# A change to a kernel

A Trainium2 kernel in raw Bass. Each change is traced through the code before it is run; then its result is given, and at the end why.

## The inputs

From the reference program:

~~~python
kernel_name = 'mk_xattn_ffn_d1_seqx_r4_77ce2e'
~~~

The reference program's inputs, by name, type and shape:

~~~text
x: float32 [16, 128, 512]
ctx_1024: float32 [16, 128, 256]
L0_xattn_Wq: float32 [512, 512]
L0_xattn_bq: float32 [512]
L0_xattn_Wk: float32 [256, 512]
L0_xattn_bk: float32 [512]
L0_xattn_Wv: float32 [256, 512]
L0_xattn_bv: float32 [512]
L0_xattn_Wkv_dca: float32 [256, 1024]
L0_xattn_bkv_dca: float32 [1024]
L0_xattn_qn_w: float32 [32]
L0_xattn_qn_b: float32 [32]
L0_xattn_kn_w: float32 [32]
L0_xattn_kn_b: float32 [32]
L0_xattn_kn_dca_w: float32 [32]
L0_xattn_kn_dca_b: float32 [32]
L0_xattn_Wo: float32 [512, 512]
L0_xattn_bo: float32 [512]
L0_ffn_kernel: float32 [512, 512]
L0_ffn_bias: float32 [512]
~~~

## The kernel

This version passes the check below. Parts that the changes do not touch are left out, as marked.

~~~python
from contextlib import ExitStack
import numpy as np
import concourse.bass as bass
from concourse import mybir
FP32 = mybir.dt.float32
FP32R = mybir.dt.float32r
FP16 = mybir.dt.float16
BF16 = mybir.dt.bfloat16
I32 = mybir.dt.int32
ALU = mybir.AluOpType
ACT = mybir.ActivationFunctionType
AX = mybir.AxisListType
class Batch:
    def __init__(self, const, reg=None):
        self.const, self.reg = const, reg
        self.parity = const % 2
    def back(self, n):
        return Batch(self.const - n, self.reg)
    def has(self, n):
        return self.reg is not None or self.const >= n
    def first(self):
        return self.reg is None and self.const == 0
    def second(self):
        return self.reg is None and self.const == 1
    def index(self):
        return self.const if self.reg is None else self.reg * 2 + self.const
# ... lines 27 to 31 left out
    def __init__(self, sem, per_batch=1, step=1):
        self.sem, self.n, self.step = sem, per_batch, step
    def of(self, batch, k=None):
        k = self.n if k is None else k
        return self.sem, batch.scaled(self.n * self.step, k * self.step)
class ParitySignal:
    def __init__(self, sems, step=16):
        self.sems, self.step = sems, step
    def sem(self, batch):
# ... lines 41 to 48 stand in the diff
    MAIN = ctx.shape[1] - DCA
    H = 16
    HD = D // H
    P = 128
    XC, YC = D // P, CD // P
    G = 4
    HG = H // G
    VW = 2 * HD + 2
# ... lines 57 to 62 left out
    with ExitStack() as stack:
        def sb(name, shape, dt=FP32):
            return stack.enter_context(nc.sbuf_tensor(name, shape, dt))
        def signal(name, per_batch=1, step=1):
            return Signal(stack.enter_context(nc.semaphore(name)), per_batch, step)
        def parity_signal(name, step=16):
            return ParitySignal([stack.enter_context(nc.semaphore(f"{name}{p}")) for p in range(2)], step)
        bank = [stack.enter_context(nc.psum_tensor(f"bank{i}", [P, 512], FP32)) for i in range(8)]
        ident = sb("ident", [P, P])
        identb = sb("identb", [P, P], BF16)
        wq_raw = sb("wq_raw", [P, XC, D])
# ... lines 74 to 80 left out
        head_mean = sb("head_mean", [P, 4, XC, H])
        prob_store = sb("prob_store", [P, 2, D])
        bias_heads, bias_mean = sb("bias_heads", [3 * H, HD]), sb("bias_mean", [3 * H, 1])
# ... lines 84 to 90 stand in the diff
        top = sb("top", [P, 4])
        pow2 = sb("pow2", [P, 2], I32)
        pow2_inv = sb("pow2_inv", [P, 2])
# ... lines 94 to 101 stand in the diff
        fk_raw = sb("fk_raw", [P, XC, D])
# ... lines 103 to 108 left out
        y_dca = sb("y_dca", [P, 2, CD])
        y_dcaT = sb("y_dcaT", [P, 2, YC, P])
# ... lines 111 to 122 stand in the diff
        q_sq, k_sq, q_n, k_n = (spent[1][:, i] for i in range(4))
# ... lines 124 to 132 left out
        q_raw = sb("q_raw", [P, 2, D])
# ... lines 134 to 137 left out
        q_hi, q_lo = sb("q_hi", [P, XC, P], FP16), sb("q_lo", [P, XC, P], FP16)
        k_hi, k_lo = sb("k_hi", [P, XC, P], FP16), sb("k_lo", [P, XC, P], FP16)
# ... lines 140 to 146 left out
        rden = sb("rden", [P, 2, HG, 2])
        seg_out = sb("seg_out", [P, 2, HG, 2, HD])
        fk_abs, fk_mag = prob_store[:, 0], seg_out[:].rearrange("p a h s d -> p (a h s d)")
# ... lines 150 to 159 stand in the diff
        idents_made, tiles_made, sel_made = signal("idents_made"), signal("tiles_made"), signal("sel_made")
# ... lines 161 to 163 left out
        wd_centred, wkv_centred, wq_centred = signal("wd_centred"), signal("wkv_centred"), signal("wq_centred")
        kvdca_ready, kvdca_copied = signal("kvdca_ready"), signal("kvdca_copied")
        wkhi_ready, wqhi_ready, wvhi_ready, wohi_ready = (
            signal(n) for n in ("wkhi_ready", "wqhi_ready", "wvhi_ready", "wohi_ready"))
# ... lines 168 to 174 stand in the diff
        dcahi_ready, dcalo_ready = signal("dcahi_ready"), signal("dcalo_ready")
# ... lines 176 to 178 left out
        fcols_ready, fwide_ready = signal("fcols_ready"), signal("fwide_ready")
# ... lines 180 to 193 stand in the diff
        kraw_ready, qraw_ready, vaug_ready = signal("kraw_ready"), signal("qraw_ready"), signal("vaug_ready")
# ... lines 195 to 200 left out
        qn_ready, kn_ready = signal("qn_ready"), signal("kn_ready")
        qhi_ready, khi_ready = signal("qhi_ready"), signal("khi_ready")
        qlo_ready, klo_ready = signal("qlo_ready"), signal("klo_ready")
# ... lines 204 to 216 left out
        fT_ready, fintT_ready, ffn_ready = signal("fT_ready"), signal("fintT_ready"), signal("ffn_ready")
        z_ready, zs_ready = signal("z_ready"), signal("zs_ready")
        yscale_steps = signal("yscale_steps", 3)
        yrnd_ready, u_ready, result_ready = signal("yrnd_ready"), signal("u_ready"), signal("result_ready")
        stored = signal("stored", 1, 16)
# ... lines 222 to 227 stand in the diff
        def half_chunks(t, half):
# ... lines 229 to 241 left out
        def run(engine, step, setup=None):
# ... lines 243 to 248 left out
        def _(sp):
            def load(into, dst, src):
                sp.dma_start(dst, src).then_inc(into.sem, 16)
            def row(v, n=P):
# ... lines 253 to 273 stand in the diff
                load(bias_split_ready, bias_split[part:part + 1].rearrange("a b (h d) -> a (b h) d", d=HD),
                     bias_parts[:, part])
            load(fk_in, fk_raw[:], chunked(ffn_kernel))
            load(wo_in, wo_raw[:], chunked(Wo))
# ... lines 278 to 282 left out
            def flat(t):
                return t.rearrange("p c n -> p (c n)")
            def store(E):
                sp.wait_ge(*result_ready.of(E))
                sp.dma_start(out[E.index()], result).then_inc(stored.sem, 16)
# ... lines 288 to 297 stand in the diff
                    k_to, q_to = k_stack[:, N.parity], q_stack[:, N.parity]
                    def spread(part, to, slots, landed):
                        for slot in slots:
                            sp.dma_start(to[HD * slot:HD * (slot + 1)].rearrange("d g c n -> d g (c n)"),
                                         flat(part[:])).then_inc(landed.sem(N), 16)
# ... lines 303 to 360 left out
        def _(pool):
# ... lines 362 to 366 left out
            for t in idents:
# ... lines 368 to 373 stand in the diff
            g.memset(v_aug[:], 0.0).then_inc(pool_steps.sem, 1)
            g.memset(minus_half[:], -0.5).then_inc(tiles_made.sem, 1)
# ... lines 376 to 381 left out
            g.memset(v_aug[0:MAIN, :, :, 2 * HD + 1:VW], 0.0).then_inc(tiles_made.sem, 1)
            g.memset(v_aug[0:MAIN, :, :, 2 * HD:2 * HD + 1], 1.0).then_inc(tiles_made.sem, 1)
            def blocks(t):
                return t.rearrange("p (c n) -> p c n", n=P)
            def setup_selected():
# ... lines 387 to 396 stand in the diff
                for n in range(2):
                    g.tensor_tensor(value_half(wv_lo[:], n), value_heads(n), value_half(wv_hi[:].bitcast(FP32), n),
                                    ALU.subtract).then_inc(wvlo_ready.sem, 1)
            def step(L, A, N, Bt, C, D):
# ... lines 401 to 414 left out
                def low(lo, n, hi, n_ready, hi_ready, put, done, keys):
                    pool.wait_ge(*n_ready.of(N))
                    pool.wait_ge(*hi_ready.of(N))
                    if N.has(1):
                        pool.wait_ge(*put.of(N.back(1)))
                    g.tensor_tensor(lo[:, :, 0:keys], blocks(n)[:, :, 0:keys], hi[:, :, 0:keys], ALU.subtract
                                    ).then_inc(done.sem, 1)
# ... lines 422 to 430 left out
                def combine(gr):
                    pool.wait_ge(*seg_ready.of(Bt, gr + 1))
                    if Bt.has(1):
# ... lines 434 to 442 stand in the diff
                        pool.wait_ge(fkscale_ready.sem, 1)
                    g.tensor_tensor(f_z, f_z, fk_scale[:], ALU.mult).then_inc(zs_ready.sem, 1)
                if N is not None:
                    if N.first():
# ... lines 447 to 451 left out
                        dca_columns(k_lo, kdca_lo)
                        dca_low(1)
                        pool.wait_ge(dcalo_ready.sem, 2)
                    else:
# ... lines 456 to 462 stand in the diff
                    if D.has(1):
                        pool.wait_ge(*u_ready.of(D.back(1)))
                    g.tensor_scalar(f_yr, f_y, f_small[:, 13:14], ROUND, ALU.mult, ALU.add
# ... lines 466 to 483 left out
                if L is not None:
                    p = L.parity
# ... lines 486 to 498 stand in the diff
            run(pool, step, {-2: setup_selected})
        @block.scalar
        def _(act):
            s = nc.scalar
            def copy(dst, src):
                return s.activation(dst, src, ACT.Copy)
            def load(into, dst, src):
                act.dma_start(dst, src).then_inc(into.sem, 16)
# ... lines 507 to 515 left out
            def setup_keys():
                for n in range(2):
                    act.wait_ge(wkv_centred.sem, n + 1)
                    copy(value_half(wk_hi[:], n), key_heads(n)).then_inc(wkhi_ready.sem, 1)
# ... lines 520 to 534 stand in the diff
                    copy(sel[:, :, lo:hi], sel_rows[:].rearrange("p (h s) -> p h s", s=2)[:, :, seg:seg + 1]
                         .to_broadcast([P, H, hi - lo])).then_inc(sel_made.sem, 1)
            def setup_columns():
                act.wait_ge(fk_in.sem, 16)
                for c in range(2):
                    s.activation(prob_store[:, c], fk_raw[:, c], ACT.Abs).then_inc(fkmag_ready.sem, 1)
            def setup_columns_left():
                act.wait_ge(fkpair_ready.sem, 1)
                for c, into in ((2, prob_store[:, 1]), (3, fk_mag)):
                    s.activation(into, fk_raw[:, c], ACT.Abs).then_inc(fkmag_ready.sem, 1)
# ... lines 545 to 574 left out
            def step(L, A, N, Bt, C, D):
                def rsqrt(ln_at, exp_at, src, sig_in, ln_sig, exp_sig, batch, k):
# ... lines 577 to 579 left out
                    s.activation(exp_at, ln_at, ACT.Exp, scale=-0.5).then_inc(exp_sig.sem, 1)
                def token_statistics():
                    p = L.parity
                    act.wait_ge(*x_loaded.of(L))
# ... lines 584 to 596 stand in the diff
                                 ).then_inc(ln1_steps.sem, 1)
# ... lines 598 to 607 left out
                def flat(t):
                    return t.rearrange("p c n -> p (c n)")
# ... lines 610 to 629 left out
                def high(hi, n, n_ready, keys, put, done):
                    act.wait_ge(*n_ready.of(N))
                    if N.has(1):
                        act.wait_ge(*put.of(N.back(1)))
                    copy(hi[:, :, 0:keys], n.rearrange("p (c n) -> p c n", n=P)[:, :, 0:keys]).then_inc(done.sem, 1)
                if N is not None:
# ... lines 636 to 639 left out
                    act.wait_ge(*v_ready.of(N))
                    if N.has(2):
                        act.wait_ge(*pv_ready.of(N.back(2)))
# ... lines 643 to 676 stand in the diff
                            act.wait_ge(bias_made.sem, 2 - n)
                            copy(bias_full[:, n], made[:, :]).then_inc(bias_copied.sem, 1)
# ... lines 679 to 694 left out
                if C is not None and not final(C):
# ... lines 696 to 698 left out
                    s.activation(f_int[:], f_rnd, ACT.Identity, bias=minus_round[:, 0:1]).then_inc(fint_ready.sem, 1)
                if Bt is not None:
                    expo(3)
                if C is not None:
# ... lines 703 to 709 stand in the diff
                        act.wait_ge(*qss_ready.of(A.back(1)))
                    s.activation(q_sq, q_raw[:, A.parity], ACT.Square).then_inc(qsq_ready.sem, 1)
# ... lines 712 to 741 left out
        def _(dve):
            v = nc.vector
            count = [0]
            def link(ins):
                count[0] += 1
                ins.then_inc(dve_steps.sem, 1)
                dve.wait_ge(dve_steps.sem, count[0])
# ... lines 749 to 778 left out
            def setup_biases():
# ... lines 780 to 783 left out
                for part in range(3):
                    cast = v.tensor_copy(bias_parts[:, part], bias_heads[:])
                    if part < 2:
                        link(cast)
                        link(v.tensor_tensor(bias_heads[:], bias_heads[:], bias_parts[:, part], ALU.subtract))
# ... lines 789 to 795 stand in the diff
                                            ALU.mult, ALU.add))
                link(v.tensor_tensor(top[:, 1:2], top[:, 1:2], top[:, 2:3], ALU.max))
                link(v.tensor_scalar(top[:, 0:2], top[:, 0:2], TINY, None, ALU.max))
                link(v.tensor_scalar(pow2[:], top[:, 0:2].bitcast(I32), EXPONENT, None, ALU.bitwise_and))
# ... lines 800 to 809 left out
            def setup_queries():
                dve.wait_ge(wd_in.sem, 16)
                centre(wd_raw[:, :, 0].rearrange("p c (h d) -> p c h d", d=HD), head_mean[:, 0, 0:YC], wd_centred)
                dve.wait_ge(wq_in.sem, 16)
                centre(wq_raw[:].rearrange("p c (h d) -> p c h d", d=HD), head_mean[:, 3], wq_centred, 2)
            def setup_squares():
                dve.wait_ge(dcasq_ready.sem, 1)
                link(v.tensor_reduce(dca_ss[:], dca_sq[:].rearrange("p j (h d) -> p j h d", d=HD), AX.X, ALU.add))
# ... lines 818 to 830 stand in the diff
                link(newton(1, dca_small[:, 0], dca_small[:, 2], dca_small[:, 3]))
                link(newton(2, dca_small[:, 3], dca_small[:, 2], dca_small[:, 4]))
                link(newton(3, dca_small[:, 4], dca_small[:, 2], dca_small[:, 5]))
# ... lines 834 to 839 left out
            def setup_columns():
                dve.wait_ge(fkmag_ready.sem, 4)
                link(v.tensor_tensor(fk_abs, prob_store[:, 0], prob_store[:, 1], ALU.max))
                v.tensor_tensor(fk_abs, prob_store[:, 0], fk_mag, ALU.max).then_inc(fkabs_ready.sem, 1)
# ... lines 844 to 884 left out
            def step(L, A, N, Bt, C, D):
# ... lines 886 to 906 left out
                def flat(t):
                    return t.rearrange("p c n -> p (c n)")
                def low_part(lo, hi, src, hi_ready, lo_used, batch, done):
                    dve.wait_ge(*hi_ready.of(batch))
                    if batch.has(1):
                        dve.wait_ge(*lo_used.of(batch.back(1)))
                    v.tensor_tensor(flat(lo[:]), src, flat(hi[:]).bitcast(FP32), ALU.subtract).then_inc(done.sem, 1)
# ... lines 914 to 920 left out
                def biased_keys():
# ... lines 922 to 927 left out
                    v.tensor_tensor(k_raw[0:MAIN, A.parity], bank[3][0:MAIN, :], bias_full[0:MAIN, 1], ALU.add
# ... lines 929 to 941 stand in the diff
                    if N.has(1):
                        dve.wait_ge(*qstack_in.of(N.back(1)))
                    v.tensor_tensor(flat(q_lo[:]), q_n, flat(q_hi[:]), ALU.subtract).then_inc(qlo_ready.sem, 1)
# ... lines 945 to 981 left out
                if N is not None and not N.second():
# ... lines 983 to 986 left out
                    if N.first():
                        setup_dca(1)
# ... lines 989 to 1000 stand in the diff
                if Bt is not None:
# ... lines 1002 to 1004 left out
                    v.tensor_copy(max_parts[:, 0:2 * H], flat(neg_max[:])).then_inc(maxhi_ready.sem, 1)
# ... lines 1006 to 1013 stand in the diff
# ... lines 1014 to 1133 left out
        def _(pe):
# ... lines 1135 to 1145 left out
            def setup_transposed():
                pe.wait_ge(dca_in.sem, 16 * 2)
                for j in range(2):
                    for c in range(YC):
                        last = tr(bank[7][:, P * (YC * j + c):P * (YC * j + c + 1)], y_dca[:, j, P * c:P * (c + 1)],
                                  ident[:])
                last.then_inc(ydcaT_ready.sem, 1)
# ... lines 1153 to 1159 left out
            def setup_values():
                pe.wait_ge(out_bias_ready.sem, 1)
                for j in range(2):
                    if j:
                        pe.wait_ge(*kn_ready.of(Batch(0)))
                    for c in range(YC):
                        last = mm(bank[7 - j][:, :], y_dcaT[:, j, c, :], wd_raw[:, c, 1, :], start=c == 0, stop=c == YC - 1)
                    last.then_inc(kvdca_ready.sem, 1)
            def setup_biases():
                pe.wait_ge(bias_split_ready.sem, 48)
# ... lines 1170 to 1182 stand in the diff
                    last = tr(bank[4 + j][:, P * c:P * (c + 1)], dca_t[:, j, P * c:P * (c + 1)], ident[:])
# ... lines 1184 to 1189 stand in the diff
            def setup_scales():
                pe.wait_ge(fcols_ready.sem, 1)
                for n in range(2):
                    for c in range(XC):
                        last = tr(bank[n][:, P * c:P * (c + 1)],
# ... lines 1195 to 1204 left out
            def step(L, A, N, Bt, C, D):
# ... lines 1206 to 1224 left out
                def weigh(gr):
# ... lines 1226 to 1238 left out
                    for h in range(HG):
                        last = mm(bank[6 + gr % 2][:, VW * h:VW * (h + 1)], probs[:, gr % 2, h],
                                  v_aug[:, Bt.parity, HG * gr + h], start=True, stop=True)
                    last.then_inc(pv_ready.sem, 1)
                if Bt is not None:
                    if Bt.first():
# ... lines 1245 to 1268 stand in the diff
                if C is not None:
                    if C.first():
                        pe.wait_ge(wolo_ready.sem, 1)
                    if final(C):
                        pe.wait_ge(*vaug_ready.of(C))
                        for half in range(2):
                            pe.wait_ge(tailhi_ready.sem, half + 1)
                            pe.wait_ge(taillo_ready.sem, half + 1)
                            done = split_product(bank[3][:, :], cT_hi, cT_lo, wo_hi, wo_lo,
# ... lines 1278 to 1284 left out
                if N is not None:
# ... lines 1286 to 1295 left out
                    for c in range(XC):
                        last = tr(bank[2][:, P * c:P * (c + 1)], q_t[:, P * c:P * (c + 1)], ident[:])
                    last.then_inc(qT_ready.sem, 1)
                    if N.first():
                        setup_dca(1)
# ... lines 1301 to 1312 stand in the diff
                        pe.wait_ge(tiles_made.sem, 5)
                    pe.wait_ge(*yhi_ready.of(A))
                    pe.wait_ge(*ylo_ready.of(A))
                    if N is not None:
                        pe.wait_ge(*vaug_ready.of(N))
                    split_product(bank[3][0:MAIN, :], yT_hi, yT_lo, wk_hi, wk_lo, range(YC), MAIN).then_inc(k_ready.sem, 1)
# ... lines 1319 to 1325 stand in the diff
                    pe.wait_ge(*xhi_ready.of(A))
                    pe.wait_ge(*xlo_ready.of(A))
                    if N is not None:
                        pe.wait_ge(*qn_ready.of(N))
# ... lines 1330 to 1355 left out
                if Bt is not None:
# ... lines 1357 to 1364 stand in the diff
                if Bt is not None:
# ... lines 1366 to 1381 left out
                if Bt is not None and final(Bt):
                    pe.wait_ge(*qn_ready.of(Bt))
                    tail_context(0)
                if C is not None:
# ... lines 1386 to 1391 stand in the diff
                if N is not None and A is not None:
# ... lines 1393 to 1395 left out
                if Bt is not None and not final(Bt):
                    pe.wait_ge(*ctx_ready.of(Bt))
                    pe.wait_ge(*seg_ready.of(Bt))
                    for c in range(XC):
                        last = tr(bank[6][:, P * c:P * (c + 1)],
                                  ctx_out[:, HG * c:HG * (c + 1)].rearrange("p h d -> p (h d)"), ident[:])
                    last.then_inc(cT_ready.sem, 1)
                if A is not None:
# ... lines 1404 to 1406 left out
                    split_product(bank[3][0:MAIN, :], yT_hi, yT_lo, wv_hi, wv_lo, range(YC), MAIN
# ... lines 1408 to 1422 stand in the diff
    out = nc.dram_tensor("out_0", shape, FP32, kind="ExternalOutput").ap()
    scratch = nc.dram_tensor("dca_scratch", (256, shape[2]), FP32, kind="Internal").ap()
    xattn_ffn(nc, *args, out, scratch)
    r = run_bass_kernel_spmd(nc, [arrays], core_ids=[0])
    return r.results[0]["out_0"]
~~~

## The check

Each version is built for the chip and then run in the instruction-level simulator with its race detector on. The run must end, and the outputs must be finite and agree with the reference within bounds. A version can fail by a data race, a semaphore race, a deadlock, NaN or inf, wrong values, a read of memory that it has not written, or a refusal by the build. The simulator fills memory that was never written with NaN and refuses most reads of bytes that still belong to an earlier tile.

## Change 1, to the kernel above

~~~diff
--- before.py
+++ after.py
@@ -41,8 +41,8 @@
         return self.sems[batch.parity]
     def of(self, batch):
         return self.sems[batch.parity], self.step * (batch.const // 2 + 1)
-def xattn_ffn(nc, x, ctx, Wq, bq, Wk, bk, Wv, bv, Wkv_dca, bkv_dca, qn_w, qn_b, kn_w, kn_b,
-              kn_dca_w, kn_dca_b, Wo, bo, ffn_kernel, ffn_bias, out, dca_scratch):
+def xattn_ffn(nc, x, ctx, Wq, bq, Wk, bk, Wv, bv, Wkv_dca, bkv_dca, Wo, bo, ffn_kernel, ffn_bias,
+              norms, columns, xyT, out, dca_scratch):
     B, T, D = x.shape
     CD = ctx.shape[2]
     DCA = 16
@@ -84,7 +84,6 @@
         bias_parts = sb("bias_parts", [3 * H, 3, HD], BF16)
         bias_full = sb("bias_full", [P, 2, D])
         ones3 = sb("ones3", [P, P], BF16)
-        norm_rows = sb("norm_rows", [1, 6, HD, HG])
         affine = sb("affine", [P, 6])
         norm_w = sb("norm_w", [P, 6, HD])
         bound = sb("bound", [P, 6])
@@ -94,8 +93,7 @@
         exp_scale = sb("exp_scale", [P, 1])
         sel = sb("sel", [P, H, P], BF16)
         sel_rows = sb("sel_rows", [P, 2 * H], BF16)
-        bv_rows = sb("bv_rows", [8, P])
-        bv_cols = sb("bv_cols", [P, 2 * XC])
+        cols = sb("cols", [P, 6 + 2 * XC])
         bv_sum = sb("bv_sum", [P, XC])
         out_bias = sb("out_bias", [P, D])
         bo_row = sb("bo_row", [P, D])
@@ -111,12 +109,13 @@
         kv_dca = sb("kv_dca", [P, 2, 2, D])
         dca_ss, dca_small = sb("dca_ss", [P, 2, H]), sb("dca_small", [P, 6, 2, H])
         kdca_hi, kdca_lo = sb("kdca_hi", [P, XC, 2 * P], FP16), sb("kdca_lo", [P, XC, 2 * P], FP16)
-        x_in, y_in = sb("x_in", [P, 2, D]), sb("y_in", [P, 2, CD])
-        x_square, x_small = sb("x_square", [P, 1]), sb("x_small", [P, 3])
-        epsilon = sb("epsilon", [P, 1])
-        x_norm = sb("x_norm", [P, 2, D])
+        x_in, xy_in = sb("x_in", [P, 2, D]), sb("xy_in", [P, 2, D + YC * MAIN])
+        x_square, x_small = sb("x_square", [P, 1]), sb("x_small", [P, 2])
+        x_rstd, x_shift = sb("x_rstd", [P, 2]), sb("x_shift", [P, 2])
+        epsilon, one = sb("epsilon", [P, 1]), sb("one", [P, 1])
+        x_spare, wq_sum, q_shift = sb("x_spare", [P, D]), sb("wq_sum", [P, D]), sb("q_shift", [P, D])
         xT_hi, xT_lo = sb("xT_hi", [P, XC, P], FP32R), sb("xT_lo", [P, XC, P], FP32R)
-        yT_hi, yT_lo = sb("yT_hi", [P, YC, P], FP32R), sb("yT_lo", [P, YC, P], FP32R)
+        yT_hi, yT_lo = sb("yT_hi", [P, YC, MAIN], FP32R), sb("yT_lo", [P, YC, MAIN], FP32R)
         spent = [t[:].rearrange("p a b n -> p (a b) n") if len(t.shape) == 4 else t[:]
                  for t in (wq_raw, wkv_raw, wo_raw, fk_raw)]
         q_t, k_t, f_z, f_y = (spent[0][:, i] for i in range(4))
@@ -150,10 +149,10 @@
         cT_hi, cT_lo = sb("cT_hi", [P, XC, P], FP32R), sb("cT_lo", [P, XC, P], FP32R)
         f_stat, f_mv, f_small = sb("f_stat", [P, 6]), sb("f_mv", [P, 2]), sb("f_small", [P, 16])
         f_int = sb("f_int", [P, D], BF16)
-        f_intT = sb("f_intT", [P, XC, P], BF16)
+        f_intT = head_mean[:].bitcast(BF16).rearrange("p a c h -> p (a c h)").rearrange("p (c n) -> p c n", n=P)
         minus_half = sb("minus_half", [P, 1])
         dca_in, wd_in, wkv_in, wq_in, wo_in = (signal(n) for n in ("dca_in", "wd_in", "wkv_in", "wq_in", "wo_in"))
-        biases_in, norms_in, bv_in, bo_in = (signal(n) for n in ("biases_in", "norms_in", "bv_in", "bo_in"))
+        biases_in, norms_in, cols_in, bo_in = (signal(n) for n in ("biases_in", "norms_in", "cols_in", "bo_in"))
         fk_in, fb_in, dca_stored = signal("fk_in"), signal("fb_in"), signal("dca_stored")
         pool_steps, dve_steps = signal("pool_steps"), signal("dve_steps")
         bias_parted = signal("bias_parted")
@@ -168,7 +167,6 @@
         wklo_ready, wqlo_ready, wvlo_ready, wolo_ready = (
             signal(n) for n in ("wklo_ready", "wqlo_ready", "wvlo_ready", "wolo_ready"))
         bias_split_ready, affine_ready = signal("bias_split_ready"), signal("affine_ready")
-        rows_made, gcols_ready = signal("rows_made"), signal("gcols_ready")
         dcasq_ready, dcass_ready, dcaln_ready, dcaexp_ready = (
             signal(n) for n in ("dcasq_ready", "dcass_ready", "dcaln_ready", "dcaexp_ready"))
         dcat_ready, dcaT_ready, dcan_ready = signal("dcat_ready"), signal("dcaT_ready"), signal("dcan_ready")
@@ -180,14 +178,16 @@
         fkscale_ready, fkint_ready, fbias_ready = signal("fkscale_ready"), signal("fkint_ready"), signal("fbias_ready")
         pow2_ready = signal("pow2_ready")
         xres_loaded = parity_signal("xres_loaded")
-        x_loaded, y_loaded = parity_signal("x_loaded"), parity_signal("y_loaded")
+        x_loaded, xy_loaded = parity_signal("x_loaded"), parity_signal("xy_loaded")
+        first_context = signal("first_context")
+        wqsum_ready, wqsum_copied = signal("wqsum_ready"), signal("wqsum_copied")
         vdca_loaded = parity_signal("vdca_loaded")
         kstack_in, qstack_in = parity_signal("kstack_in", 64), parity_signal("qstack_in", 64)
         ln1_steps = signal("ln1_steps", 3)
         epsilon_made = signal("epsilon_made")
         ln1_rstd, ln2_rstd = signal("ln1_rstd"), signal("ln2_rstd")
-        xn_ready, xplus_ready = signal("xn_ready"), signal("xplus_ready")
-        yT_ready, xT_ready = signal("yT_ready"), signal("xT_ready")
+        ln1_shift, xplus_ready = signal("ln1_shift"), signal("xplus_ready")
+        qshift_ready = signal("qshift_ready")
         yhi_ready, ylo_ready = signal("yhi_ready"), signal("ylo_ready")
         xhi_ready, xlo_ready = signal("xhi_ready"), signal("xlo_ready")
         k_ready, q_ready, v_ready = signal("k_ready"), signal("q_ready"), signal("v_ready")
@@ -222,6 +222,10 @@
         tailT_ready, tailhi_ready, taillo_ready = signal("tailT_ready"), signal("tailhi_ready"), signal("taillo_ready")
         bias_made, bias_copied = signal("bias_made"), signal("bias_copied")
         block = stack.enter_context(nc.Block())
+        def stream_in(i):
+            return xy_in[:, i, 0:D]
+        def context_in(i):
+            return xy_in[:, i, D:D + YC * MAIN]
         def final(batch):
             return batch.const == B - 1
         tail_bank = (bank[2], bank[5])
@@ -253,21 +257,17 @@
                 return v.rearrange("(a n) -> a n", a=1).to_broadcast([n, v.shape[0]])
             def chunked(w):
                 return w.rearrange("(c p) n -> p c n", p=P)
-            def tokens(i):
-                sp.dma_start(y_in[:, i], ctx[i]).then_inc(y_loaded.sems[i], 16)
-                sp.dma_start(x_in[:, i], x[i]).then_inc(x_loaded.sems[i], 16)
-            tokens(0)
             for i in range(2):
                 load(wkv_in, wkv_raw[:, i], chunked((Wk, Wv)[i]))
+            load(first_context, context_in(0), xyT[0, :, D:D + YC * MAIN])
+            sp.dma_start(x_in[:, 0], x[0]).then_inc(x_loaded.sems[0], 16)
             load(wd_in, wd_raw[:].rearrange("p c s n -> p c (s n)"), chunked(Wkv_dca))
             load(wq_in, wq_raw[:], chunked(Wq))
-            tokens(1)
-            for n, w in enumerate((qn_w, qn_b, kn_w, kn_b, kn_dca_w, kn_dca_b)):
-                load(norms_in, norm_w[:, n], row(w))
-            for n, b in enumerate((bk, bv)):
-                load(bv_in, bv_rows[2 * n:2 * n + 2].rearrange("c (h d) -> c h d", d=HD),
-                     b.rearrange("(c h s d) -> c h s d", c=2, s=2, d=HD)[:, :, 1])
-            load(bv_in, bv_rows[4:8, :], bkv_dca[D:2 * D].rearrange("(c n) -> c n", n=P))
+            sp.dma_start(stream_in(0), xyT[0, :, 0:D]).then_inc(xy_loaded.sems[0], 16)
+            sp.dma_start(x_in[:, 1], x[1]).then_inc(x_loaded.sems[1], 16)
+            sp.dma_start(xy_in[:, 1], xyT[1]).then_inc(xy_loaded.sems[1], 16)
+            load(norms_in, norm_w[:].rearrange("p n d -> p (n d)"), row(norms))
+            load(cols_in, cols[:], columns)
             sp.wait_ge(tiles_made.sem, 5)
             sp.wait_ge(bias_parted.sem, 1)
             for part in range(3):
@@ -288,10 +288,11 @@
             def step(L, A, N, Bt, C, D):
                 if L is not None and L.has(2):
                     prev = L.back(2)
-                    sp.wait_ge(*xn_ready.of(prev))
+                    sp.wait_ge(*ln1_steps.of(prev, 2))
                     sp.dma_start(x_in[:, L.parity], x[L.index()]).then_inc(x_loaded.sem(L), 16)
-                    sp.wait_ge(*yT_ready.of(prev))
-                    sp.dma_start(y_in[:, L.parity], ctx[L.index()]).then_inc(y_loaded.sem(L), 16)
+                    for read in (xhi_ready, xlo_ready, yhi_ready, ylo_ready):
+                        sp.wait_ge(*read.of(prev))
+                    sp.dma_start(xy_in[:, L.parity], xyT[L.index()]).then_inc(xy_loaded.sem(L), 16)
                 if D is not None and D.has(2):
                     store(D.back(2))
                 if N is not None:
@@ -368,6 +369,7 @@
                 g.affine_select(out=t[:], in_=t[:], compare_op=ALU.not_equal, fill=1.0, base=0,
                                 pattern=[[-1, P]], channel_multiplier=1).then_inc(idents_made.sem, 1)
             g.memset(epsilon[:], LN_EPS).then_inc(epsilon_made.sem, 1)
+            g.memset(one[:], 1.0).then_inc(epsilon_made.sem, 1)
             g.memset(ones3[:], 0.0).then_inc(pool_steps.sem, 1)
             pool.wait_ge(pool_steps.sem, 3)
             g.memset(ones3[0:3, :], 1.0).then_inc(tiles_made.sem, 1)
@@ -387,10 +389,6 @@
                 pool.wait_ge(idents_made.sem, 2)
                 g.tensor_tensor(sel_rows[:], identb[:, 0:2 * H], identb[:, 2 * H:4 * H], ALU.add
                                 ).then_inc(rows_selected.sem, 1)
-            def setup_rows():
-                pool.wait_ge(norms_in.sem, 16 * 6)
-                g.tensor_copy(norm_rows[:], norm_w[0:1].unsqueeze(3).to_broadcast([1, 6, HD, HG])
-                              ).then_inc(rows_made.sem, 1)
             def low_values():
                 pool.wait_ge(wvhi_ready.sem, 2)
                 pool.wait_ge(wd_centred.sem, 1)
@@ -434,9 +432,33 @@
                         pool.wait_ge(*cT_ready.of(Bt.back(1)))
                     g.tensor_tensor(ctx_out[:, HG * gr:HG * (gr + 1)], seg_out[:, gr % 2, :, 0], seg_out[:, gr % 2, :, 1],
                                     ALU.add).then_inc(ctx_ready.sem, 1)
+                def low_tokens(lo, hi, src, loaded, hi_ready, used, done):
+                    pool.wait_ge(*loaded)
+                    pool.wait_ge(*hi_ready.of(A))
+                    if A.has(1):
+                        pool.wait_ge(*used.of(A.back(1)))
+                    g.tensor_tensor(lo[:].rearrange("p c n -> p (c n)"), src,
+                                    hi[:].bitcast(FP32).rearrange("p c n -> p (c n)"), ALU.subtract
+                                    ).then_inc(done.sem, 1)
+                def low_context():
+                    loaded = (first_context.sem, 16) if A.first() else xy_loaded.of(A)
+                    low_tokens(yT_lo, yT_hi, context_in(A.parity), loaded, yhi_ready, v_ready, ylo_ready)
+                def low_stream():
+                    low_tokens(xT_lo, xT_hi, stream_in(A.parity), xy_loaded.of(A), xhi_ready, q_ready, xlo_ready)
+                def query_shift():
+                    if A.first():
+                        pool.wait_ge(wqsum_copied.sem, 1)
+                        pool.wait_ge(bias_copied.sem, 2)
+                    pool.wait_ge(*ln1_shift.of(A))
+                    if A.has(1):
+                        pool.wait_ge(*qraw_ready.of(A.back(1)))
+                    g.scalar_tensor_tensor(q_shift[:], wq_sum[:], x_shift[:, A.parity:A.parity + 1], bias_full[:, 0],
+                                           ALU.mult, ALU.add).then_inc(qshift_ready.sem, 1)
                 if A is not None and A.first():
+                    low_context()
                     low_values()
-                    setup_rows()
+                    low_stream()
+                    query_shift()
                 if D is not None and not final(D):
                     pool.wait_ge(*z_ready.of(D))
                     if D.first():
@@ -456,7 +478,12 @@
                         pool.wait_ge(*kstack_in.of(N.back(1)))
                         dca_columns(k_hi, kdca_hi)
                         dca_columns(k_lo, kdca_lo)
-                        low(k_lo, k_n, k_hi, kn_ready, khi_ready, kstack_in, klo_ready, MAIN)
+                if A is not None and not A.first():
+                    low_context()
+                    low_stream()
+                    query_shift()
+                if N is not None and not N.first():
+                    low(k_lo, k_n, k_hi, kn_ready, khi_ready, kstack_in, klo_ready, MAIN)
                 centred()
                 if D is not None and not final(D):
                     pool.wait_ge(*yscale_steps.of(D))
@@ -486,13 +513,15 @@
                     if L.first():
                         pool.wait_ge(tiles_made.sem, 5)
                     pool.wait_ge(*ln1_steps.of(L))
-                    g.tensor_tensor(x_small[:, 2:3], x_small[:, 1:2], minus_half[:], ALU.pow
+                    if L.has(2):
+                        pool.wait_ge(*qraw_ready.of(L.back(2)))
+                    g.tensor_tensor(x_rstd[:, p:p + 1], x_small[:, 1:2], minus_half[:], ALU.pow
                                     ).then_inc(ln1_rstd.sem, 1)
+                    pool.wait_ge(*ln1_rstd.of(L))
                     if L.has(2):
-                        pool.wait_ge(*xT_ready.of(L.back(2)))
-                    pool.wait_ge(*ln1_rstd.of(L))
-                    g.tensor_scalar(x_norm[:, p], x_in[:, p], x_small[:, 0:1], x_small[:, 2:3], ALU.add, ALU.mult
-                                    ).then_inc(xn_ready.sem, 1)
+                        pool.wait_ge(*qshift_ready.of(L.back(2)))
+                    g.tensor_tensor(x_shift[:, p:p + 1], x_small[:, 0:1], x_rstd[:, p:p + 1], ALU.mult
+                                    ).then_inc(ln1_shift.sem, 1)
                 if Bt is not None:
                     combine(2)
                     combine(3)
@@ -520,15 +549,18 @@
             def setup_transposed():
                 act.wait_ge(ydcaT_ready.sem, 1)
                 copy(y_dcaT[:].rearrange("p j c n -> p (j c n)"), bank[7][:, :]).then_inc(ydcaT_copied.sem, 1)
-            def setup_weights():
+            def setup_weights(high_stream):
                 for n in range(2):
                     act.wait_ge(wkv_in.sem, 16 * 2)
                     copy(value_half(wv_hi[:], n), value_heads(n)).then_inc(wvhi_ready.sem, 1)
                 setup_transposed()
+                high_stream()
                 for half in range(2):
                     act.wait_ge(wq_centred.sem, half + 1)
                     part = slice(XC // 2 * half, XC // 2 * (half + 1))
                     copy(wq_hi[:, part], wq_raw[:, part]).then_inc(wqhi_ready.sem, 1)
+                act.wait_ge(wqsum_ready.sem, 1)
+                copy(wq_sum[:], bank[0][:, :]).then_inc(wqsum_copied.sem, 1)
             def setup_selectors():
                 act.wait_ge(rows_selected.sem, 1)
                 for seg, lo, hi in ((0, 0, MAIN), (1, MAIN, P)):
@@ -584,13 +616,11 @@
                     if L.first():
                         act.wait_ge(epsilon_made.sem, 1)
                     if L.has(1):
-                        act.wait_ge(*xn_ready.of(L.back(1)))
-                    if L.has(2):
-                        act.wait_ge(*xT_ready.of(L.back(2)))
-                    s.activation(x_norm[:, p], x_in[:, p], ACT.Copy, scale=-1.0 / x_in.shape[2], accum_out=x_small[:, 0:1]
+                        act.wait_ge(*ln1_shift.of(L.back(1)))
+                    s.activation(x_spare[:], x_in[:, p], ACT.Copy, scale=-1.0 / x_in.shape[2], accum_out=x_small[:, 0:1]
                                  ).then_inc(ln1_steps.sem, 1)
                     act.wait_ge(*ln1_steps.of(L, 1))
-                    s.activation(x_norm[:, p], x_in[:, p], ACT.Square, bias=x_small[:, 0:1], accum_out=x_square[:]
+                    s.activation(x_spare[:], x_in[:, p], ACT.Square, bias=x_small[:, 0:1], accum_out=x_square[:]
                                  ).then_inc(ln1_steps.sem, 1)
                     act.wait_ge(*ln1_steps.of(L, 2))
                     s.activation(x_small[:, 1:2], x_square[:], ACT.Identity, bias=epsilon[:, 0:1], scale=1.0 / x_in.shape[2]
@@ -643,34 +673,36 @@
                     copy(v_aug[0:MAIN, N.parity, :, 0:HD],
                          bank[3][0:MAIN, :].rearrange("p (h d) -> p h d", d=HD)).then_inc(vaug_ready.sem, 1)
                 if A is not None:
-                    act.wait_ge(*yT_ready.of(A))
-                    if A.has(1):
+                    if A.first():
+                        act.wait_ge(first_context.sem, 16)
+                    else:
+                        act.wait_ge(*xy_loaded.of(A))
                         act.wait_ge(*v_ready.of(A.back(1)))
-                    copy(flat(yT_hi[:]), bank[1][:, 0:CD]).then_inc(yhi_ready.sem, 1)
-                    act.wait_ge(*xT_ready.of(A))
-                    if A.has(1):
-                        act.wait_ge(*q_ready.of(A.back(1)))
-                    copy(flat(xT_hi[:]), bank[0][:, :]).then_inc(xhi_ready.sem, 1)
+                    copy(flat(yT_hi[:]), context_in(A.parity)).then_inc(yhi_ready.sem, 1)
+                    def high_stream():
+                        act.wait_ge(*xy_loaded.of(A))
+                        if A.has(1):
+                            act.wait_ge(*q_ready.of(A.back(1)))
+                        copy(flat(xT_hi[:]), stream_in(A.parity)).then_inc(xhi_ready.sem, 1)
                     if A.first():
                         setup_keys()
-                        setup_weights()
+                        setup_weights(high_stream)
+                    else:
+                        high_stream()
                 if N is not None:
                     if N.first():
                         setup_dca(0)
                     normed(kT_ready, 6, MAIN, 2, k_n, kn_ready, klo_ready)
                     normed(qT_ready, 2, P, 0, q_n, qn_ready, qlo_ready)
                     high(k_hi, k_n, kn_ready, MAIN, kstack_in, khi_ready)
-                if Bt is not None and Bt.first():
                     high(q_hi, q_n, qn_ready, P, qstack_in, qhi_ready)
                 if Bt is not None:
                     act.wait_ge(*maxP_ready.of(Bt))
                     if Bt.has(1):
                         act.wait_ge(*shifted_ready.of(Bt.back(1)))
                     copy(maxT[:], bank[1][:, :].bitcast(BF16)[:, 0:P]).then_inc(maxT_ready.sem, 1)
-                if N is not None and not (Bt is not None and Bt.first()):
-                    high(q_hi, q_n, qn_ready, P, qstack_in, qhi_ready)
-                    if N.first():
-                        setup_columns_left()
+                if N is not None and N.first():
+                    setup_columns_left()
                 if A is not None:
                     if A.first():
                         for n, made in ((1, bank[1]), (0, bank[7])):
@@ -703,7 +735,7 @@
                     act.wait_ge(*fT_ready.of(C))
                     if C.has(1):
                         act.wait_ge(*ffn_ready.of(C.back(1)))
-                    copy(flat(f_intT[:]), bank[1][:, :].bitcast(BF16)[:, 0:P * XC]).then_inc(fintT_ready.sem, 1)
+                    copy(flat(f_intT), bank[1][:, :].bitcast(BF16)[:, 0:P * XC]).then_inc(fintT_ready.sem, 1)
                 if A is not None:
                     act.wait_ge(*qraw_ready.of(A))
                     if A.has(1):
@@ -789,7 +821,7 @@
                     else:
                         cast.then_inc(bias_parted.sem, 1)
             def setup_norms():
-                dve.wait_ge(norms_in.sem, 16 * 6)
+                dve.wait_ge(norms_in.sem, 16)
                 link(v.tensor_reduce(bound[:], norm_w[:], AX.X, ALU.max, apply_absolute_value=True))
                 pairs = bound[:].rearrange("p (n s) -> p n s", s=2)
                 link(v.scalar_tensor_tensor(top[:, 0:3], pairs[:, :, 0], float(HD) ** 0.5, pairs[:, :, 1],
@@ -818,13 +850,12 @@
                 v.tensor_scalar(dca_small[:, 0], dca_ss[:], 1.0 / HD, HEAD_EPS, ALU.mult, ALU.add
                                 ).then_inc(dcass_ready.sem, 1)
             def setup_affine():
-                dve.wait_ge(gcols_ready.sem, 1)
-                v.tensor_scalar(affine[:, 0:2], bank[6][:, 0:2], pow2_inv[:, 0:1], None, ALU.mult
+                dve.wait_ge(cols_in.sem, 16)
+                v.tensor_scalar(affine[:, 0:2], cols[:, 0:2], pow2_inv[:, 0:1], None, ALU.mult
                                 ).then_inc(affine_ready.sem, 1)
-                v.tensor_scalar(affine[:, 2:6], bank[6][:, 2:6], pow2_inv[:, 1:2], None, ALU.mult
+                v.tensor_scalar(affine[:, 2:6], cols[:, 2:6], pow2_inv[:, 1:2], None, ALU.mult
                                 ).then_inc(affine_ready.sem, 1)
-                link(v.tensor_copy(bv_cols[:], bank[6][:, 8:8 + 2 * XC]))
-                v.tensor_tensor(bv_sum[:], bv_cols[:, 0:XC], bv_cols[:, XC:2 * XC], ALU.add
+                v.tensor_tensor(bv_sum[:], cols[:, 6:6 + XC], cols[:, 6 + XC:6 + 2 * XC], ALU.add
                                 ).then_inc(bv_sum_ready.sem, 1)
             def setup_scales():
                 dve.wait_ge(dcaexp_ready.sem, 1)
@@ -929,13 +960,13 @@
                                     ).then_inc(kraw_ready.sem, 1)
                 def biased_queries():
                     dve.wait_ge(*q_ready.of(A))
-                    if A.first():
-                        dve.wait_ge(bias_copied.sem, 2)
                     if A.has(2):
                         dve.wait_ge(*qt_ready.of(A.back(2)))
                         dve.wait_ge(*qsq_ready.of(A.back(2)))
-                    v.tensor_tensor(q_raw[:, A.parity], bank[2][:, :], bias_full[:, 0], ALU.add
-                                    ).then_inc(qraw_ready.sem, 1)
+                    dve.wait_ge(*qshift_ready.of(A))
+                    dve.wait_ge(*ln1_rstd.of(A))
+                    v.scalar_tensor_tensor(q_raw[:, A.parity], bank[2][:, :], x_rstd[:, A.parity:A.parity + 1], q_shift[:],
+                                           ALU.mult, ALU.add).then_inc(qraw_ready.sem, 1)
                 def low_query():
                     dve.wait_ge(*qn_ready.of(N))
                     dve.wait_ge(*qhi_ready.of(N))
@@ -989,12 +1020,8 @@
                         setup_pairs()
                 if Bt is not None and Bt.first():
                     setup_ffn_bias()
-                if A is not None:
-                    low_part(yT_lo, yT_hi, bank[1][:, 0:CD], yhi_ready, v_ready, A, ylo_ready)
-                    if A.first():
-                        setup_queries()
-                if Bt is not None and Bt.first():
-                    low_part(xT_lo, xT_hi, bank[0][:, :], xhi_ready, q_ready, A, xlo_ready)
+                if A is not None and A.first():
+                    setup_queries()
                 if Bt is not None:
                     maxima(2)
                     maxima(3)
@@ -1006,8 +1033,6 @@
                     dve.wait_ge(*maxhi_ready.of(Bt))
                     v.tensor_tensor(max_parts[:, 2 * H:4 * H], flat(neg_max[:]), max_parts[:, 0:2 * H], ALU.subtract
                                     ).then_inc(maxlo_ready.sem, 1)
-                if A is not None and not (Bt is not None and Bt.first()):
-                    low_part(xT_lo, xT_hi, bank[0][:, :], xhi_ready, q_ready, A, xlo_ready)
                 if A is not None:
                     if A.first():
                         low_queries()
@@ -1170,13 +1195,12 @@
                 pe.wait_ge(ydcaT_copied.sem, 1)
                 for n, to in ((1, bank[1]), (0, bank[7])):
                     mm(to[:, :], ones3[0:3, :], bias_split[:, n], start=True, stop=True).then_inc(bias_made.sem, 1)
-            def setup_columns():
-                pe.wait_ge(rows_made.sem, 1)
-                for n in range(6):
-                    mm(bank[6][:, n:n + 1], norm_rows[0:1, n].rearrange("a d g -> a (d g)"), ident[0:1, 0:1],
-                       start=True, stop=True)
-                pe.wait_ge(bv_in.sem, 16 * 3)
-                tr(bank[6][:, 8:16], bv_rows[:], ident[0:8, 0:8]).then_inc(gcols_ready.sem, 1)
+            def setup_sums():
+                pe.wait_ge(epsilon_made.sem, 2)
+                for c in range(XC):
+                    pe.wait_ge(wq_centred.sem, 1 if c < XC // 2 else 2)
+                    last = mm(bank[0][:, :], one[:].to_broadcast([P, P]), wq_raw[:, c, :], start=c == 0, stop=c == XC - 1)
+                last.then_inc(wqsum_ready.sem, 1)
             def setup_dca(j):
                 pe.wait_ge(dcat_ready.sem, j + 1)
                 for c in range(XC):
@@ -1184,6 +1208,7 @@
                 last.then_inc(dcaT_ready.sem, 1)
             def setup_columns_wide():
                 pe.wait_ge(fkabs_ready.sem, 1)
+                pe.wait_ge(wqsum_copied.sem, 1)
                 for c in range(XC):
                     last = tr(bank[0][:, P * c:P * (c + 1)], fk_abs[:, P * c:P * (c + 1)], ident[:])
                 last.then_inc(fkT_ready.sem, 1)
@@ -1245,24 +1270,8 @@
                         pe.wait_ge(sel_made.sem, 2)
                 if N is not None and N.first():
                     setup_output()
-                if A is not None:
-                    p = A.parity
-                    pe.wait_ge(*y_loaded.of(A))
-                    if A.const == 2:
-                        pe.wait_ge(fkscale_ready.sem, 2)
-                    for c in range(YC):
-                        last = tr(bank[1][:, P * c:P * (c + 1)], y_in[:, p, P * c:P * (c + 1)], ident[:])
-                    last.then_inc(yT_ready.sem, 1)
-                    pe.wait_ge(*xn_ready.of(A))
-                    if C is not None and C.has(1):
-                        pe.wait_ge(*z_ready.of(C.back(1)))
-                    elif A.has(1):
-                        pe.wait_ge(*xlo_ready.of(A.back(1)))
-                    for c in range(XC):
-                        last = tr(bank[0][:, P * c:P * (c + 1)], x_norm[:, p, P * c:P * (c + 1)], ident[:])
-                    last.then_inc(xT_ready.sem, 1)
-                    if A.first():
-                        setup_transposed()
+                if A is not None and A.first():
+                    setup_transposed()
                 if Bt is not None:
                     scores(2)
                     scores(3)
@@ -1301,12 +1310,9 @@
                 def transposed_maxima():
                     pe.wait_ge(*maxhi_ready.of(Bt))
                     pe.wait_ge(*maxlo_ready.of(Bt))
-                    if A is not None:
-                        pe.wait_ge(*yhi_ready.of(A))
-                        pe.wait_ge(*ylo_ready.of(A))
+                    if Bt.first():
+                        pe.wait_ge(fkscale_ready.sem, 2)
                     tr(bank[1][:, :].bitcast(BF16)[:, 0:P], max_parts[:], identb[:]).then_inc(maxP_ready.sem, 1)
-                if Bt is not None and not Bt.first():
-                    transposed_maxima()
                 if A is not None:
                     if A.first():
                         pe.wait_ge(wklo_ready.sem, 2)
@@ -1319,7 +1325,9 @@
                     if A.first():
                         setup_biases()
                         setup_keys()
-                        setup_columns()
+                        setup_sums()
+                if Bt is not None and not Bt.first():
+                    transposed_maxima()
                 if A is not None:
                     if A.first():
                         pe.wait_ge(wqlo_ready.sem, 1)
@@ -1357,8 +1365,6 @@
                     weigh(2)
                 if C is not None:
                     pe.wait_ge(*fint_ready.of(C))
-                    if A is not None:
-                        pe.wait_ge(*ylo_ready.of(A))
                     for c in range(XC):
                         last = tr(bank[1][:, :].bitcast(BF16)[:, P * c:P * (c + 1)], f_int[:, P * c:P * (c + 1)], identb[:])
                     last.then_inc(fT_ready.sem, 1)
@@ -1386,6 +1392,8 @@
                     if C.first():
                         pe.wait_ge(fkint_ready.sem, 2)
                     pe.wait_ge(*fintT_ready.of(C))
+                    if C.has(1):
+                        pe.wait_ge(*z_ready.of(C.back(1)))
                     for c in range(XC):
                         last = mm(bank[0][:, :], f_intT[:, c, :], fk_int[:, c, :], start=c == 0, stop=c == XC - 1)
                     last.then_inc(ffn_ready.sem, 1)
@@ -1408,15 +1416,27 @@
                                   ).then_inc(v_ready.sem, 1)
             run(pe, step)
 _INS = ["x", "ctx_1024", "L0_xattn_Wq", "L0_xattn_bq", "L0_xattn_Wk", "L0_xattn_bk", "L0_xattn_Wv", "L0_xattn_bv",
-        "L0_xattn_Wkv_dca", "L0_xattn_bkv_dca", "L0_xattn_qn_w", "L0_xattn_qn_b", "L0_xattn_kn_w", "L0_xattn_kn_b",
-        "L0_xattn_kn_dca_w", "L0_xattn_kn_dca_b", "L0_xattn_Wo", "L0_xattn_bo", "L0_ffn_kernel", "L0_ffn_bias"]
+        "L0_xattn_Wkv_dca", "L0_xattn_bkv_dca", "L0_xattn_Wo", "L0_xattn_bo", "L0_ffn_kernel", "L0_ffn_bias"]
+_NORMS = ["L0_xattn_qn_w", "L0_xattn_qn_b", "L0_xattn_kn_w", "L0_xattn_kn_b", "L0_xattn_kn_dca_w", "L0_xattn_kn_dca_b"]
+def laid_out(inputs):
+    x, ctx = (np.asarray(inputs[name]) for name in ("x", "ctx_1024"))
+    norms = [np.asarray(inputs[name]) for name in _NORMS]
+    bk, bv, bd = (np.asarray(inputs[f"L0_xattn_{name}"]) for name in ("bk", "bv", "bkv_dca"))
+    hd, D = norms[0].shape[0], x.shape[2]
+    group = 128 // hd
+    values = [b.reshape(-1, 2, hd)[:, 1] for b in (bk, bv)]
+    columns = [np.repeat(w, group) for w in norms]
+    columns += list(np.concatenate(values).reshape(-1, 128)) + list(bd[D:].reshape(-1, 128))
+    tokens = [t.reshape(t.shape[0], t.shape[1], -1, 128).transpose(0, 3, 2, 1).reshape(t.shape[0], 128, -1)
+              for t in (x, ctx[:, :ctx.shape[1] - 16])]
+    return {"norms": np.concatenate(norms), "columns": np.stack(columns, axis=1), "tokens_T": np.concatenate(tokens, axis=2)}
 def kernel(**inputs):
     import concourse.bacc as bacc
     from concourse.bass_utils import run_bass_kernel_spmd
     nc = bacc.Bacc("TRN2", target_bir_lowering=False, num_devices=1)
     arrays, args = {}, []
-    for name in _INS:
-        a = np.ascontiguousarray(inputs[name])
+    for name, a in [(name, inputs[name]) for name in _INS] + list(laid_out(inputs).items()):
+        a = np.ascontiguousarray(a)
         arrays[f"in_{name}"] = a
         args.append(nc.dram_tensor(f"in_{name}", a.shape, mybir.dt.from_np(a.dtype), kind="ExternalInput").ap())
     shape = tuple(arrays["in_x"].shape)
~~~

### Trace

**Step 1. The diff in order.**
- Signature: norm weights out; `norms, columns, xyT` in.
- SBUF: out go `norm_rows`, `bv_rows`, `bv_cols`, `y_in`, `x_norm`, the own `f_intT`. In come `cols`, `xy_in`, `x_rstd`, `x_shift`, `one`, `x_spare`, `wq_sum`, `q_shift`. `yT_hi/lo` narrow to MAIN; `f_intT` aliases `head_mean`.
- Semaphores: `cols_in`, `xy_loaded`, `first_context`, `wqsum_ready`, `wqsum_copied`, `ln1_shift`, `qshift_ready` in; `bv_in`, `y_loaded`, `rows_made`, `gcols_ready`, `xn_ready`, `yT_ready`, `xT_ready` out.
- SP: new load order, reload waits on four reads.
- Pool: `one` memset; `low_tokens`, `query_shift`; `k_lo` later; `x_rstd`, `x_shift`.
- Activation: `wq_sum` copy, highs from `xy_in`, `q_hi` always before `maxT`.
- Vector: `setup_affine` from `cols`; new `biased_queries`; `low_part` calls removed.
- PE: `setup_sums` on bank 0; token transposes gone; waits on banks 0 and 1 moved; `transposed_maxima` after the k product.
- Host: `laid_out`.

**Step 2. Shapes and host layout.** `bank[7]` holds 2·YC·128 ≤ 512 columns, consistent with YC = 2, D = 512, XC = 4, HD = 32, MAIN = 112. `tokens_T` becomes (B, 128, 4·128 + 2·112 = 736), equal to `D + YC * MAIN`. Element [p, c, t] is token t, feature 128c+p, as the transpose gave. `columns` has 6 repeats of each weight by 4, matching the old `"a d g -> a (d g)"`, then 4 rows from bk/bv odd heads and 4 from `bkv_dca[D:]`: 14 columns, as `cols`. `cols[:, 6:10] + cols[:, 10:14]` are the old columns 8..15. The dict order matches the signature's `norms, columns, xyT`. `norms` has 192 values and `norm_w` flattens to 192; one DMA gives 16, and the wait is 16.

**Step 3. Arithmetic.** `x_small[:, 0:1]` accumulates -mean. `x_shift = -mean * rstd`. The query is `rstd * (x Wq) + x_shift * sum(Wq) + bq`, which equals the normalised product. `setup_sums` multiplies 128 columns of ones by each centred chunk, accumulating over c = 0..3 with one start, so every partition receives the column sum. Both product and sum use centred Wq: the PE waits `wq_centred` 1, then 2. The mean term is small next to the product, so cancellation is mild.

**Step 4. `epsilon_made` gets two increments.** Can Activation's wait for 1 be met by the wrong one? Both are Pool memsets, epsilon first. The consecutive Pool instructions complete through one FIFO engine, and the increment comes on an instruction's completion over all eight cores; each core finishes its share of the first before the second. PE waits for 2 and therefore sees `one` written.

**Step 5. Statistics buffers.** Act waits `ln1_shift.of(L-1)` before rewriting `x_small`; that signal follows the pow and the multiply. Its two writes of `x_spare` have `ln1_steps.of(L, 1)` between them, and the third instruction waits for the second, so the next batch's write is ordered too. `x_rstd[p]` is rewritten only after `qraw_ready.of(L-2)`, its Vector reader. `x_shift[p]` waits `qshift_ready.of(L-2)`. For L = 2 these are values 1 and 1. `q_shift` waits `qraw_ready.of(A-1)`. Same-engine read-after-write on Pool is covered by `ln1_rstd.of(L)` and `ln1_shift.of(A)`.

**Step 6. `xy_in`.** Batch 0 arrives in two DMAs on disjoint columns: context on `first_context` (16), stream on `xy_loaded[0]` (16). The context readers take `first_context` on A.first. Batch 2 waits 16·(2//2+1) = 32. The reload of a slot waits `xhi`, `xlo`, `yhi`, `ylo` of L-2, all four readers. `x_in` has only Act as reader; `ln1_steps.of(prev, 2)` is past both reads. No two loads on one parity semaphore are in flight together.

**Step 7. First A trip, a cycle?** Act: yhi(0), wk_hi, wv_hi, y_dcaT copy, xhi, wq_hi, then waits `wqsum_ready`. PE: transposes of y_dca, then k product waiting yhi and ylo. Pool makes ylo first in `low_context`, then needs `wvhi_ready` 2 and `wd_centred`, both from engines not waiting on it. PE then makes biases (needs `ydcaT_copied`, already given), `setup_keys`, `setup_sums`. Act gets `wqsum_ready`, copies, later copies biases; Pool's `query_shift` needs both and comes after `low_stream`, so the q product is fed. The waits inside PE `setup_keys` are left out; one on `bias_copied` would close a cycle, but no printed line shows it.

**Step 8. Later trips, a cycle?** Pool reaches `low_context` after `z_ready(D)` and `kstack_in(N-1)`, both rooted in earlier work. `v_ready(A-1)`, `q_ready(A-1)` and `qraw_ready(A-1)` belong to the prior step. For N.first, Pool also does `dca_low(1)` before `low_context(1)`, while PE issues `setup_dca(1)` ahead of the k product, so PE's share precedes. Where Act makes the second `dcahi_ready` is left out. Act's `q_hi` before `maxT` needs its own `qn_ready` and `qstack_in(N-1)`, from the prior step; PE issues the q transposes before `transposed_maxima`. The last trips have N None, so only `maxT` remains.

**Step 9. Bank 1.** Readers outside the setup copies: `maxT` copy and `f_intT` copy. The next `transposed_maxima` follows the PE's `fintT_ready.of(C)` of the prior step. The f_int transposes follow the weighing of Bt, which depends on `maxT`; the deciding wait there is in left-out lines. The yT data that the removed `ylo_ready` waits guarded no longer live there. The setup scales in bank 1 are covered by `fkscale_ready.sem, 2` on Bt.first.

**Step 10. Bank 0.** `setup_sums` is read by Act; `setup_columns_wide` waits `wqsum_copied`. The ffn product waits `z_ready.of(C-1)`, its earlier reader, and on the first C `fkint_ready` 2. For the last C, C-1 is not final and has its z.

**Step 11. Aliases.** `head_mean` is 4·4·16·4 = 1024 bytes and `f_intT` 4·128·2 = 1024. Its last centring reads belong to setup on Vector; the first write follows `fT_ready(0)`, much later in data order. `wq_raw` now has a PE reader: `q_t`, `k_t` are N-step data, after Vector has waited `q_ready(0)`, which PE gives after `setup_sums`.

**Step 12. Legality and space.** Pool operands (`xy_in`, `xT_hi`, `wq_sum`, `bias_full`) are all SBUF. Vector reads one PSUM tensor, `bank[2]`. `scalar_tensor_tensor` on Pool is new in the printed lines; the Trainium skill does not say it is refused. Growth: 5888 + 3·2048 + 56 added against about 11,040 removed, near 1.1 KiB; the total cannot be formed. Semaphores: beyond renames, five out, five in.

**Step 13. Weighing.** No printed line yields a fault. The riskiest new access is Vector's read of `x_rstd` and `q_shift` in `biased_queries`, closed by `dve.wait_ge(*qshift_ready.of(A))` and `ln1_rstd.of(A)`, with reuse guarded by `qraw_ready`. Remaining doubts are a cycle through left-out setup lines, SBUF space and the Pool instruction. The forecast is a pass.

Verdict before the run: it passes the check (chance of passing: 75 in 100).

### Result

The version was refused by the build.

~~~text
ValueError: I-554: Engine Pool is invalid for TensorScalarPtr instruction. Must be DVE. A scalar_tensor_tensor runs only on the Vector engine (DVE), and the compiler refuses the program. Use nc.vector.scalar_tensor_tensor
  line 528, in _: run(pool, step, {-2: setup_selected})
  line 251, in run: step(*stages(t))
  line 461, in step: query_shift()
  line 455, in query_shift: g.scalar_tensor_tensor(q_shift[:], wq_sum[:], x_shift[:, A.parity:A.parity + 1], bias_full[:, 0],
~~~

## Trying a fix

The message says that `scalar_tensor_tensor` runs only on the Vector engine. Its innermost frame, line 455, is the new `g.scalar_tensor_tensor(q_shift[:], wq_sum[:], ...)` in `query_shift`; line 461 is its call for the first batch. The change put this instruction on Pool, and step 12 of the trace noticed that but accepted it. No other printed Pool line uses it. A repair that keeps the shift on Pool has to form `wq_sum * x_shift + bias` from instructions that Pool accepts: the passing kernel ran `g.tensor_scalar` with per-partition scalars and `g.tensor_tensor`. The sum reads what the product wrote, so it needs a wait on the product's completion. With two increments per batch, `qshift_ready.of(A, 1)` marks the product and the readers' `of(A)` marks the sum. Splitting on Pool keeps the shift there and leaves the Vector order alone.

~~~diff
--- before.py
+++ after.py
@@ -188,5 +188,5 @@
         ln1_rstd, ln2_rstd = signal("ln1_rstd"), signal("ln2_rstd")
         ln1_shift, xplus_ready = signal("ln1_shift"), signal("xplus_ready")
-        qshift_ready = signal("qshift_ready")
+        qshift_ready = signal("qshift_ready", 2)
         yhi_ready, ylo_ready = signal("yhi_ready"), signal("ylo_ready")
         xhi_ready, xlo_ready = signal("xhi_ready"), signal("xlo_ready")
@@ -453,6 +453,9 @@
                     if A.has(1):
                         pool.wait_ge(*qraw_ready.of(A.back(1)))
-                    g.scalar_tensor_tensor(q_shift[:], wq_sum[:], x_shift[:, A.parity:A.parity + 1], bias_full[:, 0],
-                                           ALU.mult, ALU.add).then_inc(qshift_ready.sem, 1)
+                    g.tensor_scalar(q_shift[:], wq_sum[:], x_shift[:, A.parity:A.parity + 1], None, ALU.mult
+                                    ).then_inc(qshift_ready.sem, 1)
+                    pool.wait_ge(*qshift_ready.of(A, 1))
+                    g.tensor_tensor(q_shift[:], q_shift[:], bias_full[:, 0], ALU.add
+                                    ).then_inc(qshift_ready.sem, 1)
                 if A is not None and A.first():
                     low_context()
~~~

Both kinds of instruction are already used on Pool, `tensor_scalar` with a per-partition scalar and `tensor_tensor`. Batch 0 waits for 1 between them and its readers wait for 2; batch 1 uses 3 and 4. The next batch's first increment follows `qraw_ready`, hence Vector's earlier wait. No buffer or semaphore is added. The remaining risk is a fault that the build refusal hid, such as a cycle through left-out setup lines, SBUF space, or the broadcast operand of `setup_sums`. A pass is more likely. Chance of passing: 77 in 100.

The patched version passed the check.

The run confirms that Pool accepts the two-instruction form and that the check found nothing else to refuse; the patched version was not run on a chip. The patch cures the fault and keeps the shift on Pool. It gives up the fused instruction: Pool now waits at `qshift_ready.of(A, 1)` between product and sum, so that the sum reads the finished product. The message's own remedy, `nc.vector.scalar_tensor_tensor`, was not tried. The hunks passed together, and neither was run alone.

## Why change 1 failed

The rule that decides the case comes from the build: a `scalar_tensor_tensor` runs only on the Vector engine. The pointer scalar alone is not the fault, because Pool's `g.tensor_scalar(f_yr, f_y, f_small[:, 13:14], ROUND, ALU.mult, ALU.add` stands in the passing kernel.

Before the change Vector added the query bias, with `v.tensor_tensor(q_raw[:, A.parity], bank[2][:, :], bias_full[:, 0], ALU.add)`, so Pool had no such instruction to issue there.

On a chip. The build refuses this version, so no program exists and nothing reaches a chip.

The trace in hindsight. Step 12 went wrong. It noticed that "`scalar_tensor_tensor` on Pool is new in the printed lines" and then let it pass for want of a rule against it. It checked that the operands lie in SBUF, which settles memory access but not whether the engine has the instruction.

The printed code gave a warning. The printed `scalar_tensor_tensor` in the passing kernel, in `setup_norms`, goes through `v`, while Pool's printed arithmetic uses `g.tensor_tensor` and `g.tensor_scalar`. That pattern is a hint, not a proof. A reader who knows the engine rule could decide the case from the one line.

Step 13 said "No printed line yields a fault", which was false: the Pool call is a printed line of the diff. It listed "the Pool instruction" among the doubts but named Vector's read in `biased_queries` as the riskiest access. The doubts about a cycle and about SBUF space did not come true in the patched version, which adds no buffer and passed the check.

These counts hold: 736 columns, 14 columns in `cols`, 1024 bytes for `f_intT`, and five semaphores each way beyond renames. The full SBUF count, by tensor sizes, is 12,108 bytes per partition added against 11,044 removed. Step 12 left out the 20 bytes of `x_rstd`, `x_shift` and `one`, and by tensor sizes the growth is 1,064 bytes, nearer 1.0 KiB than its 1.1 KiB.

To carry over. When a change issues an instruction on an engine where the passing code never issues it, check that the engine accepts that instruction as well as its operands. In this case a `scalar_tensor_tensor` had to be on Vector, although Pool took `tensor_scalar` with a pointer scalar and `tensor_tensor`.
